# A change to a kernel

A Trainium2 kernel in Tile for eight cores. Each change is traced through the code before it is run; then its result is given, and at the end why.

## The inputs

From the reference program:

~~~python
kernel_name = 'mk_audio_tower_d1_tok_aud1d512_r4_1fe26c'
~~~

The reference program's inputs, by name, type and shape, before any split over the cores:

~~~text
x: bfloat16 [64, 5000]
L0_tok_weight: bfloat16 [16, 5000, 128]
L0_tok_bias: bfloat16 [16, 128]
L0_tok_mask: bfloat16 [5000, 128]
L0_attn_gamma: bfloat16 [128]
L0_attn_w_qkv: bfloat16 [128, 1536]
L0_attn_b_qkv: bfloat16 [1536]
L0_attn_w_a: bfloat16 [128, 512]
L0_attn_b_a: bfloat16 [512]
L0_attn_w_out: bfloat16 [512, 128]
L0_attn_b_out: bfloat16 [128]
L0_ffn_Ws: bfloat16 [128, 8]
L0_ffn_bs: bfloat16 [8]
L0_ffn_W1: bfloat16 [8, 128, 512]
L0_ffn_b1: bfloat16 [8, 512]
L0_ffn_W2: bfloat16 [8, 512, 128]
L0_ffn_b2: bfloat16 [8, 128]
~~~

## The kernel

This version passes the check below.

~~~python
import concourse.bass as bass
import concourse.tile as tile
from concourse import mybir
from concourse.masks import make_identity
BF = mybir.dt.bfloat16
F32 = mybir.dt.float32
U32 = mybir.dt.uint32
ALU = mybir.AluOpType
ACTF = mybir.ActivationFunctionType
PSUM = bass.MemoryType.PSUM
ALL = [list(range(8))]
G8 = ("core_a", "core_b", "hbm")
CH = 5
NQ = 125
QA = 112
E = 16
B = 64
T = 128
GROUPS = (3, 3, 3, 3, 2, 1, 1)
def input_shard_spec():
    return {
        "x": (None, G8),
        "L0_tok_weight": (None, G8, None),
        "L0_tok_mask": (G8, None),
    }
def after(tc, dma, inst, why):
    tc.add_manual_dep(dma.ins, inst.ins.name,
                      mybir.DependencyInfo(mybir.DependencyClass.Sync, mybir.DependencyReason.DATA), reason=why)
def kernel(tc, ins, outs):
    nc = tc.nc
    x, W, mask = ins["x"], ins["L0_tok_weight"], ins["L0_tok_mask"]
    out = outs[0]
    W1, W2 = ins["L0_ffn_W1"], ins["L0_ffn_W2"]
    flat = "p a b -> p (a b)"
    with tc.sbuf_pool(name="sb", bufs=1) as sb, tc.tile_pool(name="ps", bufs=1, space=PSUM) as ps:
        xs = sb.tile([B, NQ * CH], BF, name="xs")
        nc.sync.dma_start(out=xs[:], in_=x[:, :])
        mk = sb.tile([128, CH * 128], BF, name="mk")
        mview = mask[:, :].rearrange("(q c) p -> q (c p)", c=CH)
        nc.sync.dma_start(out=mk[:QA], in_=mview[:QA])
        nc.scalar.dma_start(out=mk[QA:NQ], in_=mview[QA:])
        wv = W[:, :, :].rearrange("e (q c) p -> q e (c p)", c=CH)
        wt = sb.tile([128, E, CH * 128], BF, name="wt")
        nc.scalar.dma_start(out=wt[QA:NQ], in_=wv[QA:])
        e0 = 0
        for n in GROUPS:
            nc.sync.dma_start(out=wt[:QA, e0:e0 + n], in_=wv[:QA, e0:e0 + n])
            e0 += n
        wa = sb.tile([128, 512], BF, name="wa")
        nc.sync.dma_start(out=wa[:], in_=ins["L0_attn_w_a"][:, :])
        wqkv = sb.tile([128, 1536], BF, name="wqkv")
        nc.sync.dma_start(out=wqkv[:], in_=ins["L0_attn_w_qkv"][:, :])
        rows = sb.tile([1, 1536 + 512 + 128 + 8 + 128], BF, name="rows")
        off = {}
        o = 0
        for nm, n in (("L0_attn_b_qkv", 1536), ("L0_attn_b_a", 512), ("L0_attn_b_out", 128),
                      ("L0_ffn_bs", 8), ("L0_attn_gamma", 128)):
            nc.gpsimd.dma_start(out=rows[:, o:o + n], in_=ins[nm][:].unsqueeze(0))
            off[nm] = o
            o += n
        def row(nm, a, n):
            return rows[:, off[nm] + a:off[nm] + a + n]
        tb = sb.tile([E, 128], BF, name="tb")
        nc.gpsimd.dma_start(out=tb[:], in_=ins["L0_tok_bias"][:, :])
        wsr = sb.tile([128, 8], BF, name="wsr")
        nc.gpsimd.dma_start(out=wsr[:], in_=ins["L0_ffn_Ws"][:, :])
        b1 = sb.tile([8, 512], BF, name="b1")
        nc.gpsimd.dma_start(out=b1[:], in_=ins["L0_ffn_b1"][:, :])
        b2 = sb.tile([8, 128], BF, name="b2")
        nc.gpsimd.dma_start(out=b2[:], in_=ins["L0_ffn_b2"][:, :])
        ident = sb.tile([128, 128], BF, name="ident")
        make_identity(nc, ident[:])
        warm = sb.tile([128, 1], F32, name="warm")
        one1 = sb.tile([128, 1], F32, name="one1")
        nc.vector.memset(one1[:], 1.0)
        nc.scalar.activation(out=warm[:], in_=one1[:], func=ACTF.Sqrt)
        cm = sb.tile([128, 4, 16], BF, name="cm")
        nc.gpsimd.memset(cm[:], 1.0)
        for g in range(2):
            v = cm[g * 64:(g + 1) * 64]
            nc.gpsimd.affine_select(out=v, in_=v, compare_op=ALU.is_ge, fill=0.0, base=0,
                                    pattern=[[16, 4], [1, 16]], channel_multiplier=-1)
            nc.gpsimd.affine_select(out=v, in_=v, compare_op=ALU.is_ge, fill=0.0, base=0,
                                    pattern=[[-16, 4], [0, 16]], channel_multiplier=1)
        ones = sb.tile([1, 128], BF, name="ones")
        nc.gpsimd.memset(ones[:], 1.0)
        sel = sb.tile([E, 8, E], BF, name="sel")
        nc.gpsimd.tensor_copy(out=sel[:], in_=ident[:E, :E].unsqueeze(1).to_broadcast([E, 8, E]))
        d0 = sb.tile([128, 16, 16], F32, name="d0")
        nc.gpsimd.memset(d0[:], 1.0)
        nc.gpsimd.memset(d0[:, :, 0:1], 0.0)
        epsb = sb.tile([128, 1], F32, name="epsb")
        nc.gpsimd.memset(epsb[:], 1e-5)
        cen = sb.tile([128, 128], BF, name="cen")
        nc.gpsimd.tensor_scalar(out=cen[:], in0=ident[:], scalar1=-1.0 / 128.0, scalar2=None, op0=ALU.add)
        io8 = sb.tile([128, 8], F32, name="io8")
        nc.gpsimd.iota(io8[:], pattern=[[1, 8]], base=0, channel_multiplier=0,
                       allow_small_or_imprecise_dtypes=True)
        dia = sb.tile([128, 8, 128], BF, name="dia")
        nc.gpsimd.memset(dia[:], -1.0)
        for e in range(8):
            nc.gpsimd.affine_select(out=dia[:, e], in_=dia[:, e], compare_op=ALU.not_equal, fill=float(e), base=0,
                                    pattern=[[-1, 128]], channel_multiplier=1)
        onesq = sb.tile([128, 128], BF, name="onesq")
        nc.gpsimd.memset(onesq[:], 1.0)
        xtp = ps.tile([128, CH, B], BF, name="xtp", tag="b0")
        xv = xs[:].rearrange("b (q c) -> b c q", c=CH)
        for c in range(CH):
            nc.tensor.transpose(xtp[:NQ, c], xv[:, c], ident[:B, :B])
        xt = sb.tile([128, CH, B], BF, name="xt")
        nc.vector.tensor_copy(out=xt[:NQ], in_=xtp[:NQ])
        hp = [ps.tile([128, 8, B], F32, name=f"hp{i}", tag=f"b{1 + i}") for i in range(2)]
        e0 = 0
        for gi, n in enumerate(GROUPS):
            wm = sb.tile([128, n, CH * 128], BF, name=f"wm{gi}")
            nc.vector.tensor_tensor(out=wm[:NQ], in0=wt[:NQ, e0:e0 + n],
                                    in1=mk[:NQ].unsqueeze(1).to_broadcast([NQ, n, CH * 128]), op=ALU.mult)
            for k in range(n):
                e = e0 + k
                for c in range(CH):
                    nc.tensor.matmul(hp[e // 8][:, e % 8], wm[:NQ, k, c * 128:(c + 1) * 128], xt[:NQ, c],
                                     start=(e % 8 == 0 and c == 0), stop=(e % 8 == 7 and c == CH - 1),
                                     skip_group_check=True)
            e0 += n
        mine = sb.tile([128, B, E], BF, name="mine")
        recv = sb.tile([128, 8 * T], BF, name="recv")
        nc.scalar.copy(out=mine[:, :, 0:8].rearrange("p b e -> p e b"), in_=hp[0][:])
        nc.scalar.copy(out=mine[:, :B // 2, 8:].rearrange("p b e -> p e b"), in_=hp[1][:, :, :B // 2])
        nc.vector.tensor_copy(out=mine[:, B // 2:, 8:].rearrange("p b e -> p e b"), in_=hp[1][:, :, B // 2:])
        with tc.collective(replica_groups=ALL, shared_outs=[recv[:]], sems=1) as cc:
            (rs,) = cc.sems
            inc = cc.remote_dma_broadcast_einops(recv[:], mine[:].rearrange("p b e -> p (b e)"), remote_sem=rs,
                                                 rearrange="R p (S t) -> S p (R t)")
            cc.wait_inc(rs, inc, acquire=[recv[:]])
        qp = ps.tile([128, 4, 128], F32, name="qp", tag="b3")
        kp = ps.tile([128, 4, 128], F32, name="kp", tag="b4")
        ap_ = ps.tile([128, 4, 128], F32, name="ap_", tag="b5")
        vp = ps.tile([128, 512], F32, name="vp", tag="b6")
        for pt, nm, base in ((ap_, "L0_attn_b_a", 0), (kp, "L0_attn_b_qkv", 512), (qp, "L0_attn_b_qkv", 0)):
            for c in range(4):
                nc.tensor.matmul(pt[:, c], row(nm, base + c * 128, 128), ones[:], start=(c == 0), stop=False,
                                 skip_group_check=True)
        nc.tensor.matmul(vp[:], ones[:], row("L0_attn_b_qkv", 1024, 512), start=True, stop=False)
        gp = ps.tile([128, 32], F32, name="gp", tag="b0")
        nc.tensor.matmul(gp[:, 0:1], row("L0_attn_gamma", 0, 128), ones[:, :1], start=True, stop=False,
                         skip_group_check=True)
        nc.tensor.matmul(gp[:, 8:16], ones[:], row("L0_ffn_bs", 0, 8), start=False, stop=False, skip_group_check=True)
        nc.tensor.matmul(gp[:, 16:24], cen[:], wsr[:], start=False, stop=True, skip_group_check=True)
        gam = sb.tile([128, 1], F32, name="gam")
        nc.vector.tensor_copy(out=gam[:], in_=gp[:, 0:1])
        bsb = sb.tile([128, 8], F32, name="bsb")
        nc.vector.tensor_copy(out=bsb[:], in_=gp[:, 8:16])
        wsc = sb.tile([128, 8], BF, name="wsc")
        nc.vector.tensor_copy(out=wsc[:], in_=gp[:, 16:24])
        h = ps.tile([128, 128], F32, name="h", tag="b7")
        nc.tensor.matmul(h[:], sel[:].rearrange("k a b -> k (a b)"), tb[:], start=True, stop=False)
        for r in range(8):
            nc.tensor.matmul(h[:], recv[:, r * T:(r + 1) * T], ident[:], start=False, stop=(r == 7))
        st = sb.tile([128, 6], F32, name="st")
        mv = sb.tile([128, 2], F32, name="mv")
        bn1 = nc.vector.bn_stats(out=st[:], in_=h[:])
        nc.vector.bn_aggr(out=mv[:], in_=st[:])
        cv = sb.tile([128, 1], F32, name="cv")
        nc.vector.tensor_scalar(out=cv[:], in0=mv[:, 1:2], scalar1=1e-5 * 1e-24 / 128.0, scalar2=None, op0=ALU.max)
        sd = sb.tile([128, 1], F32, name="sd")
        nc.scalar.activation(out=sd[:], in_=cv[:], func=ACTF.Sqrt)
        sc = sb.tile([128, 1], F32, name="sc")
        nc.vector.reciprocal(out=sc[:], in_=sd[:])
        warm2 = sb.tile([128, 1], F32, name="warm2")
        nc.scalar.activation(out=warm2[:], in_=sd[:], func=ACTF.Ln)
        xh = sb.tile([128, 128], BF, name="xh")
        nc.vector.tensor_scalar(out=xh[:], in0=h[:], scalar1=mv[:, 0:1], scalar2=sc[:],
                                op0=ALU.subtract, op1=ALU.mult)
        xhp = ps.tile([128, 128], BF, name="xhp", tag="b0")
        nc.tensor.transpose(xhp[:], xh[:], ident[:])
        xT = sb.tile([128, 128], BF, name="xT")
        nc.vector.tensor_scalar(out=xT[:], in0=xhp[:], scalar1=gam[:], scalar2=None, op0=ALU.mult)
        wo = sb.tile([128, 4, 128], BF, name="wo")
        after(tc, nc.sync.dma_start(out=wo[:], in_=ins["L0_attn_w_out"][:, :].rearrange("(c p) d -> p c d", p=128)),
              bn1, "behind the exchange")
        w1 = sb.tile([128, 8, 512], BF, name="w1")
        w2 = sb.tile([128, 8, 4, 128], BF, name="w2")
        w1v = W1[:, :, :].rearrange("e d f -> d e f")
        w2v = W2[:, :, :].rearrange("e (p c) d -> p e c d", c=4)
        for i in range(2):
            after(tc, nc.sync.dma_start(out=w1[:, i * 4:(i + 1) * 4], in_=w1v[:, i * 4:(i + 1) * 4]),
                  bn1, "behind the exchange")
        for i in range(2):
            after(tc, nc.sync.dma_start(out=w2[:, i * 4:(i + 1) * 4], in_=w2v[:, i * 4:(i + 1) * 4]),
                  bn1, "behind the exchange")
        for c in range(4):
            nc.tensor.matmul(ap_[:, c], wa[:, c * 128:(c + 1) * 128], xT[:], start=False, stop=(c == 3),
                             skip_group_check=True)
        for c in range(4):
            nc.tensor.matmul(kp[:, c], wqkv[:, 512 + c * 128:512 + (c + 1) * 128], xT[:], start=False, stop=(c == 3),
                             skip_group_check=True)
        for c in range(4):
            nc.tensor.matmul(qp[:, c], wqkv[:, c * 128:(c + 1) * 128], xT[:], start=False, stop=(c == 3),
                             skip_group_check=True)
        nc.tensor.matmul(vp[:], xT[:], wqkv[:, 1024:1536], start=False, stop=True)
        nc.tensor.matmul(h[:], ones[:], row("L0_attn_b_out", 0, 128), start=False, stop=False, skip_group_check=True)
        u = sb.tile([128, 4, 128], F32, name="u")
        uc = sb.tile([128, 4, 128], F32, name="uc")
        la = sb.tile([128, 4, 128], F32, name="la")
        L = sb.tile([128, 4, 128], F32, name="L")
        ac = sb.tile([128, 4, 128], F32, name="ac")
        ai = sb.tile([128, 4, 128], F32, name="ai")
        qs = sb.tile([128, 4, 128], BF, name="qs")
        ks = sb.tile([128, 4, 128], BF, name="ks")
        vs = sb.tile([128, 512], BF, name="vs")
        HALF = [slice(0, 2), slice(2, 4)]
        for s in HALF:
            nc.scalar.activation(out=u[:, s], in_=ap_[:, s], func=ACTF.Exp, scale=-1.0)
            nc.vector.tensor_scalar(out=uc[:, s], in0=u[:, s], scalar1=1e10 - 1.0, scalar2=None, op0=ALU.min)
            nc.scalar.activation(out=la[:, s], in_=uc[:, s], func=ACTF.Ln, bias=1.0)
            nc.vector.tensor_tensor_scan(out=L[:, s].rearrange(flat), data0=d0[:].rearrange(flat),
                                         data1=la[:, s].rearrange(flat), initial=0.0, op0=ALU.mult, op1=ALU.add)
        nc.scalar.copy(out=vs[:], in_=vp[:])
        for s in HALF:
            nc.scalar.activation(out=ac[:, s], in_=L[:, s], func=ACTF.Exp, scale=-1.0)
            nc.scalar.activation(out=ai[:, s], in_=L[:, s], func=ACTF.Exp)
            nc.vector.scalar_tensor_tensor(out=qs[:, s], in0=qp[:, s], scalar=0.125, in1=ac[:, s],
                                           op0=ALU.mult, op1=ALU.mult)
            nc.vector.scalar_tensor_tensor(out=ks[:, s], in0=ai[:, s], scalar=1e8, in1=kp[:, s],
                                           op0=ALU.min, op1=ALU.mult)
        cmv = cm[:].rearrange(flat).unsqueeze(1).to_broadcast([128, 4, 64])
        at = []
        for par in range(2):
            s = ps.tile([128, 4, 64], F32, name=f"s{par}", tag=f"b{1 + par}")
            lo = par * 64
            for c in range(4):
                for g in range(2):
                    tk = slice(g * 64, (g + 1) * 64)
                    nc.tensor.matmul(s[tk, c], ks[lo:lo + 64, c, tk], qs[lo:lo + 64, c, tk], start=True, stop=True)
            a = sb.tile([128, 4, 64], BF, name=f"at{par}")
            nc.vector.tensor_tensor(out=a[:], in0=s[:], in1=cmv, op=ALU.mult)
            at.append(a)
        os_ = sb.tile([128, 4, 128], BF, name="os_")
        for g in range(2):
            tk = slice(g * 64, (g + 1) * 64)
            op_ = ps.tile([128, 4, 64], F32, name=f"op{g}", tag=f"b{3 + g}")
            for c in range(4):
                for par in range(2):
                    hd = 2 * c + par
                    nc.tensor.matmul(op_[par * 64:(par + 1) * 64, c], vs[tk, hd * 64:(hd + 1) * 64], at[par][tk, c],
                                     start=True, stop=True)
            if g == 0:
                nc.scalar.copy(out=os_[:, :, tk], in_=op_[:])
            else:
                nc.vector.tensor_copy(out=os_[:, :, tk], in_=op_[:])
        for c in range(4):
            nc.tensor.matmul(h[:], os_[:, c], wo[:, c], start=False, stop=(c == 3), skip_group_check=True)
        hb = sb.tile([128, 128], BF, name="hb")
        nc.scalar.copy(out=hb[:], in_=h[:])
        st2 = sb.tile([128, 6], F32, name="st2")
        mv2 = sb.tile([128, 2], F32, name="mv2")
        nc.vector.bn_stats(out=st2[:], in_=h[:])
        nc.vector.bn_aggr(out=mv2[:], in_=st2[:])
        ln2 = sb.tile([128, 1], F32, name="ln2")
        nc.scalar.activation(out=ln2[:], in_=mv2[:, 1:2], func=ACTF.Ln, bias=epsb[:])
        rs2 = sb.tile([128, 1], F32, name="rs2")
        nc.scalar.activation(out=rs2[:], in_=ln2[:], func=ACTF.Exp, scale=-0.5)
        warm3 = sb.tile([128, 1], F32, name="warm3")
        nc.scalar.activation(out=warm3[:], in_=rs2[:], func=ACTF.Gelu)
        hTp = ps.tile([128, 128], BF, name="hTp", tag="b0")
        nc.tensor.transpose(hTp[:], hb[:], ident[:])
        hT = sb.tile([128, 128], BF, name="hT")
        nc.vector.tensor_copy(out=hT[:], in_=hTp[:])
        rl = ps.tile([128, 8], F32, name="rl", tag="b5")
        nc.tensor.matmul(rl[:], hT[:], wsc[:], start=True, stop=True)
        lgs = sb.tile([128, 8], F32, name="lgs")
        nc.vector.scalar_tensor_tensor(out=lgs[:], in0=rl[:], scalar=rs2[:], in1=bsb[:], op0=ALU.mult, op1=ALU.add)
        m8 = sb.tile([128, 8], F32, name="m8")
        nc.vector.max(out=m8[:], in_=lgs[:])
        i8 = sb.tile([128, 8], U32, name="i8")
        nc.vector.max_index(out=i8[:], in_max=m8[:], in_values=lgs[:])
        idf = sb.tile([128, 1], F32, name="idf")
        nc.vector.tensor_copy(out=idf[:], in_=i8[:, 0:1])
        x2 = sb.tile([128, 128], BF, name="x2")
        nc.vector.tensor_scalar(out=x2[:], in0=h[:], scalar1=mv2[:, 0:1], scalar2=rs2[:],
                                op0=ALU.subtract, op1=ALU.mult)
        D = sb.tile([128, 8, 128], BF, name="D")
        nc.vector.tensor_scalar(out=D[:], in0=dia[:], scalar1=idf[:], scalar2=None, op0=ALU.is_equal)
        ohb = sb.tile([128, 8], BF, name="ohb")
        nc.vector.tensor_scalar(out=ohb[:], in0=io8[:], scalar1=idf[:], scalar2=None, op0=ALU.is_equal)
        xm = sb.tile([128, 8, 128], BF, name="xm")
        for i in range(2):
            xmp = ps.tile([128, 512], F32, name=f"xmp{i}", tag=f"b{1 + i}")
            nc.tensor.matmul(xmp[:], x2[:], D[:, i * 4:(i + 1) * 4].rearrange(flat), start=True, stop=True)
            if i == 0:
                nc.vector.tensor_copy(out=xm[:, i * 4:(i + 1) * 4].rearrange(flat), in_=xmp[:])
            else:
                nc.scalar.copy(out=xm[:, i * 4:(i + 1) * 4].rearrange(flat), in_=xmp[:])
        ohp = ps.tile([8, 128], BF, name="ohp", tag="b0")
        nc.tensor.transpose(ohp[:], ohb[:], ident[:])
        ohT = sb.tile([8, 128], BF, name="ohT")
        nc.vector.tensor_copy(out=ohT[:], in_=ohp[:])
        obc = sb.tile([128, 8, 128], BF, name="obc")
        for i in range(2):
            obp = ps.tile([128, 512], F32, name=f"obp{i}", tag=f"b{3 + i}")
            nc.tensor.matmul(obp[:], onesq[:], D[:, i * 4:(i + 1) * 4].rearrange(flat), start=True, stop=True)
            if i == 0:
                nc.vector.tensor_copy(out=obc[:, i * 4:(i + 1) * 4].rearrange(flat), in_=obp[:])
            else:
                nc.scalar.copy(out=obc[:, i * 4:(i + 1) * 4].rearrange(flat), in_=obp[:])
        y = ps.tile([128, 128], F32, name="y", tag="b1")
        gts = []
        for c in range(4):
            zp = ps.tile([128, 128], F32, name=f"zp{c}", tag=f"b{5 + c % 2}")
            for e in range(8):
                nc.tensor.matmul(zp[:], w1[:, e, bass.ds(c, 128, step=4)], xm[:, e], start=(e == 0), stop=False)
            nc.tensor.matmul(zp[:], b1[:, bass.ds(c, 128, step=4)], ohT[:], start=False, stop=True)
            gt_ = sb.tile([128, 128], BF, name=f"g{c}")
            nc.scalar.activation(out=gt_[:], in_=zp[:], func=ACTF.Gelu)
            gm = sb.tile([128, 8, 128], BF, name=f"gm{c}")
            nc.vector.tensor_tensor(out=gm[:], in0=obc[:], in1=gt_[:].unsqueeze(1).to_broadcast([128, 8, 128]), op=ALU.mult)
            gts.append(gm)
        nc.tensor.matmul(y[:], ohT[:], b2[:], start=True, stop=False)
        for c in range(4):
            for e in range(8):
                nc.tensor.matmul(y[:], gts[c][:, e], w2[:, e, c], start=False, stop=(c == 3 and e == 7))
        sh = sb.tile([128, 8], F32, name="sh")
        nc.vector.tensor_scalar(out=sh[:], in0=lgs[:], scalar1=m8[:, 0:1], scalar2=None, op0=ALU.subtract)
        th = sb.tile([128, 8], F32, name="th")
        nc.scalar.activation(out=th[:], in_=sh[:], func=ACTF.Tanh, scale=0.5)
        den = sb.tile([128, 8], F32, name="den")
        nc.vector.tensor_scalar(out=den[:], in0=th[:], scalar1=-1.0, scalar2=1.0, op0=ALU.mult, op1=ALU.add)
        rden = sb.tile([128, 8], F32, name="rden")
        nc.vector.reciprocal(out=rden[:], in_=den[:])
        ex = sb.tile([128, 8], F32, name="ex")
        nc.vector.scalar_tensor_tensor(out=ex[:], in0=th[:], scalar=1.0, in1=rden[:], op0=ALU.add, op1=ALU.mult)
        ssum = sb.tile([128, 1], F32, name="ssum")
        nc.vector.tensor_reduce(out=ssum[:], in_=ex[:], axis=mybir.AxisListType.X, op=ALU.add)
        pm = sb.tile([128, 1], F32, name="pm")
        nc.vector.reciprocal(out=pm[:], in_=ssum[:])
        h2s = sb.tile([128, 128], F32, name="h2s")
        nc.scalar.copy(out=h2s[:], in_=h[:])
        fin = sb.tile([128, 128], BF, name="fin")
        nc.vector.scalar_tensor_tensor(out=fin[:], in0=y[:], scalar=pm[:], in1=h2s[:], op0=ALU.mult, op1=ALU.add)
        allr = sb.tile([128, 8 * 128], BF, name="allr")
        with tc.collective(replica_groups=ALL, shared_outs=[allr[:]], sems=1) as cc:
            (rs,) = cc.sems
            inc = cc.remote_dma_broadcast_einops(allr[:], fin[:], remote_sem=rs,
                                                 repeat="R (a b) p -> S (R a) (b p)", sizes={"b": 8})
            cc.wait_inc(rs, inc, acquire=[allr[:]])
        nc.sync.dma_start(out=out[:, :, :].rearrange("b e p -> (b e p)").rearrange("(q f) -> q f", q=128), in_=allr[:])
~~~

## The check

Each version is built for the chip and then run in the instruction-level simulator with its race detector on. The run must end, and the outputs must be finite and agree with the reference within bounds. A version can fail by a data race, a semaphore race, a deadlock, NaN or inf, wrong values, a read of memory that it has not written, or a refusal by the build. The simulator fills memory that was never written with NaN and refuses most reads of bytes that still belong to an earlier tile. Tile gives a tile its slot at its first write; tiles of one tag take their slots in the order in which the code first writes them, while other ready work may be reordered; a deadlock over slots is found when the kernel is built.

## Change 1, to the kernel above

~~~diff
--- before.py
+++ after.py
@@ -16,7 +16,8 @@
 E = 16
 B = 64
 T = 128
-GROUPS = (3, 3, 3, 3, 2, 1, 1)
+GROUPS = (1, 3, 3, 3, 3, 1, 1, 1)
+BANKS = ((0, 8), (8, 14), (14, 16))
 def input_shard_spec():
     return {
         "x": (None, G8),
@@ -33,14 +34,15 @@
     W1, W2 = ins["L0_ffn_W1"], ins["L0_ffn_W2"]
     flat = "p a b -> p (a b)"
     with tc.sbuf_pool(name="sb", bufs=1) as sb, tc.tile_pool(name="ps", bufs=1, space=PSUM) as ps:
+        nc.scalar.preload_act_table_set("natural_log_exp_and_others")
+        wv = W[:, :, :].rearrange("e (q c) p -> q e (c p)", c=CH)
+        mview = mask[:, :].rearrange("(q c) p -> q (c p)", c=CH)
+        wt = sb.tile([128, E, CH * 128], BF, name="wt")
+        mk = sb.tile([128, CH * 128], BF, name="mk")
         xs = sb.tile([B, NQ * CH], BF, name="xs")
-        nc.sync.dma_start(out=xs[:], in_=x[:, :])
-        mk = sb.tile([128, CH * 128], BF, name="mk")
-        mview = mask[:, :].rearrange("(q c) p -> q (c p)", c=CH)
+        nc.scalar.dma_start(out=xs[:], in_=x[:, :])
         nc.sync.dma_start(out=mk[:QA], in_=mview[:QA])
         nc.scalar.dma_start(out=mk[QA:NQ], in_=mview[QA:])
-        wv = W[:, :, :].rearrange("e (q c) p -> q e (c p)", c=CH)
-        wt = sb.tile([128, E, CH * 128], BF, name="wt")
         nc.scalar.dma_start(out=wt[QA:NQ], in_=wv[QA:])
         e0 = 0
         for n in GROUPS:
@@ -50,49 +52,48 @@
         nc.sync.dma_start(out=wa[:], in_=ins["L0_attn_w_a"][:, :])
         wqkv = sb.tile([128, 1536], BF, name="wqkv")
         nc.sync.dma_start(out=wqkv[:], in_=ins["L0_attn_w_qkv"][:, :])
+        tb = sb.tile([E, 128], BF, name="tb")
+        nc.scalar.dma_start(out=tb[:], in_=ins["L0_tok_bias"][:, :])
         rows = sb.tile([1, 1536 + 512 + 128 + 8 + 128], BF, name="rows")
         off = {}
         o = 0
         for nm, n in (("L0_attn_b_qkv", 1536), ("L0_attn_b_a", 512), ("L0_attn_b_out", 128),
                       ("L0_ffn_bs", 8), ("L0_attn_gamma", 128)):
-            nc.gpsimd.dma_start(out=rows[:, o:o + n], in_=ins[nm][:].unsqueeze(0))
+            nc.scalar.dma_start(out=rows[:, o:o + n], in_=ins[nm][:].unsqueeze(0))
             off[nm] = o
             o += n
         def row(nm, a, n):
             return rows[:, off[nm] + a:off[nm] + a + n]
-        tb = sb.tile([E, 128], BF, name="tb")
-        nc.gpsimd.dma_start(out=tb[:], in_=ins["L0_tok_bias"][:, :])
         wsr = sb.tile([128, 8], BF, name="wsr")
-        nc.gpsimd.dma_start(out=wsr[:], in_=ins["L0_ffn_Ws"][:, :])
+        nc.scalar.dma_start(out=wsr[:], in_=ins["L0_ffn_Ws"][:, :])
         b1 = sb.tile([8, 512], BF, name="b1")
-        nc.gpsimd.dma_start(out=b1[:], in_=ins["L0_ffn_b1"][:, :])
+        nc.scalar.dma_start(out=b1[:], in_=ins["L0_ffn_b1"][:, :])
         b2 = sb.tile([8, 128], BF, name="b2")
-        nc.gpsimd.dma_start(out=b2[:], in_=ins["L0_ffn_b2"][:, :])
+        nc.scalar.dma_start(out=b2[:], in_=ins["L0_ffn_b2"][:, :])
         ident = sb.tile([128, 128], BF, name="ident")
         make_identity(nc, ident[:])
-        warm = sb.tile([128, 1], F32, name="warm")
-        one1 = sb.tile([128, 1], F32, name="one1")
-        nc.vector.memset(one1[:], 1.0)
-        nc.scalar.activation(out=warm[:], in_=one1[:], func=ACTF.Sqrt)
-        cm = sb.tile([128, 4, 16], BF, name="cm")
-        nc.gpsimd.memset(cm[:], 1.0)
-        for g in range(2):
-            v = cm[g * 64:(g + 1) * 64]
-            nc.gpsimd.affine_select(out=v, in_=v, compare_op=ALU.is_ge, fill=0.0, base=0,
-                                    pattern=[[16, 4], [1, 16]], channel_multiplier=-1)
-            nc.gpsimd.affine_select(out=v, in_=v, compare_op=ALU.is_ge, fill=0.0, base=0,
-                                    pattern=[[-16, 4], [0, 16]], channel_multiplier=1)
         ones = sb.tile([1, 128], BF, name="ones")
         nc.gpsimd.memset(ones[:], 1.0)
         sel = sb.tile([E, 8, E], BF, name="sel")
         nc.gpsimd.tensor_copy(out=sel[:], in_=ident[:E, :E].unsqueeze(1).to_broadcast([E, 8, E]))
-        d0 = sb.tile([128, 16, 16], F32, name="d0")
-        nc.gpsimd.memset(d0[:], 1.0)
-        nc.gpsimd.memset(d0[:, :, 0:1], 0.0)
+        cen = sb.tile([128, 128], BF, name="cen")
+        nc.gpsimd.tensor_scalar(out=cen[:], in0=ident[:], scalar1=-1.0 / 128.0, scalar2=None, op0=ALU.add)
+        avg = sb.tile([128, 128], BF, name="avg")
+        nc.gpsimd.memset(avg[:], 1.0 / 128.0)
+        tiny = sb.tile([128, 1], F32, name="tiny")
+        nc.gpsimd.memset(tiny[:], 1e-36)
         epsb = sb.tile([128, 1], F32, name="epsb")
         nc.gpsimd.memset(epsb[:], 1e-5)
-        cen = sb.tile([128, 128], BF, name="cen")
-        nc.gpsimd.tensor_scalar(out=cen[:], in0=ident[:], scalar1=-1.0 / 128.0, scalar2=None, op0=ALU.add)
+        tri = sb.tile([128, 8, 16], BF, name="tri")
+        nc.gpsimd.memset(tri[:], 1.0)
+        nc.gpsimd.affine_select(out=tri[:], in_=tri[:], compare_op=ALU.is_ge, fill=0.0, base=0,
+                                pattern=[[16, 8], [1, 16]], channel_multiplier=-1)
+        nc.gpsimd.affine_select(out=tri[:], in_=tri[:], compare_op=ALU.is_ge, fill=0.0, base=0,
+                                pattern=[[-16, 8], [0, 16]], channel_multiplier=1)
+        cm = sb.tile([128, 64], BF, name="cm")
+        trif = tri[:].rearrange(flat)
+        for g in range(2):
+            nc.gpsimd.tensor_copy(out=cm[g * 64:(g + 1) * 64], in_=trif[g * 64:(g + 1) * 64, g * 64:(g + 1) * 64])
         io8 = sb.tile([128, 8], F32, name="io8")
         nc.gpsimd.iota(io8[:], pattern=[[1, 8]], base=0, channel_multiplier=0,
                        allow_small_or_imprecise_dtypes=True)
@@ -101,96 +102,100 @@
         for e in range(8):
             nc.gpsimd.affine_select(out=dia[:, e], in_=dia[:, e], compare_op=ALU.not_equal, fill=float(e), base=0,
                                     pattern=[[-1, 128]], channel_multiplier=1)
-        onesq = sb.tile([128, 128], BF, name="onesq")
-        nc.gpsimd.memset(onesq[:], 1.0)
         xtp = ps.tile([128, CH, B], BF, name="xtp", tag="b0")
         xv = xs[:].rearrange("b (q c) -> b c q", c=CH)
         for c in range(CH):
             nc.tensor.transpose(xtp[:NQ, c], xv[:, c], ident[:B, :B])
         xt = sb.tile([128, CH, B], BF, name="xt")
         nc.vector.tensor_copy(out=xt[:NQ], in_=xtp[:NQ])
-        hp = [ps.tile([128, 8, B], F32, name=f"hp{i}", tag=f"b{1 + i}") for i in range(2)]
+        hp = [ps.tile([128, b - a, B], F32, name=f"hp{i}", tag=t)
+              for i, ((a, b), t) in enumerate(zip(BANKS, ("b1", "b2", "b3")))]
+        mine = sb.tile([128, B, E], BF, name="mine")
+        recv = sb.tile([128, 8 * T], BF, name="recv")
         e0 = 0
+        bk = 0
         for gi, n in enumerate(GROUPS):
             wm = sb.tile([128, n, CH * 128], BF, name=f"wm{gi}")
-            nc.vector.tensor_tensor(out=wm[:NQ], in0=wt[:NQ, e0:e0 + n],
-                                    in1=mk[:NQ].unsqueeze(1).to_broadcast([NQ, n, CH * 128]), op=ALU.mult)
             for k in range(n):
                 e = e0 + k
+                nc.vector.tensor_tensor(out=wm[:NQ, k], in0=wt[:NQ, e], in1=mk[:NQ], op=ALU.mult)
+                a, b = BANKS[bk]
                 for c in range(CH):
-                    nc.tensor.matmul(hp[e // 8][:, e % 8], wm[:NQ, k, c * 128:(c + 1) * 128], xt[:NQ, c],
-                                     start=(e % 8 == 0 and c == 0), stop=(e % 8 == 7 and c == CH - 1),
+                    nc.tensor.matmul(hp[bk][:, e - a], wm[:NQ, k, c * 128:(c + 1) * 128], xt[:NQ, c],
+                                     start=(e == a and c == 0), stop=(e == b - 1 and c == CH - 1),
                                      skip_group_check=True)
+                if e == b - 1:
+                    dst = mine[:, :, a:b].rearrange("p b e -> p e b")
+                    if bk < 2:
+                        nc.scalar.copy(out=dst, in_=hp[bk][:])
+                    else:
+                        nc.vector.tensor_copy(out=dst, in_=hp[bk][:])
+                    bk += 1
             e0 += n
-        mine = sb.tile([128, B, E], BF, name="mine")
-        recv = sb.tile([128, 8 * T], BF, name="recv")
-        nc.scalar.copy(out=mine[:, :, 0:8].rearrange("p b e -> p e b"), in_=hp[0][:])
-        nc.scalar.copy(out=mine[:, :B // 2, 8:].rearrange("p b e -> p e b"), in_=hp[1][:, :, :B // 2])
-        nc.vector.tensor_copy(out=mine[:, B // 2:, 8:].rearrange("p b e -> p e b"), in_=hp[1][:, :, B // 2:])
         with tc.collective(replica_groups=ALL, shared_outs=[recv[:]], sems=1) as cc:
             (rs,) = cc.sems
             inc = cc.remote_dma_broadcast_einops(recv[:], mine[:].rearrange("p b e -> p (b e)"), remote_sem=rs,
                                                  rearrange="R p (S t) -> S p (R t)")
             cc.wait_inc(rs, inc, acquire=[recv[:]])
+        bt = sb.tile([128, 128], BF, name="bt")
+        btp = ps.tile([128, 128], F32, name="btp", tag="b5")
+        nc.tensor.matmul(btp[:], tb[:], sel[:].rearrange("k a b -> k (a b)"), start=True, stop=True)
+        nc.scalar.copy(out=bt[:], in_=btp[:])
+        gp = ps.tile([128, 17], F32, name="gp", tag="b0")
+        nc.tensor.matmul(gp[:, 0:1], row("L0_attn_gamma", 0, 128), ones[:, :1], start=True, stop=False,
+                         skip_group_check=True)
+        nc.tensor.matmul(gp[:, 1:9], ones[:], row("L0_ffn_bs", 0, 8), start=False, stop=False, skip_group_check=True)
+        nc.tensor.matmul(gp[:, 9:17], cen[:], wsr[:], start=False, stop=True, skip_group_check=True)
+        gps = sb.tile([128, 17], F32, name="gps")
+        nc.scalar.copy(out=gps[:], in_=gp[:, 0:17])
+        gam = gps[:, 0:1]
+        bsb = gps[:, 1:9]
+        wsc = sb.tile([128, 2, 8], BF, name="wsc")
+        nc.gpsimd.tensor_copy(out=wsc[:, 0], in_=gps[:, 9:17])
+        nc.gpsimd.tensor_tensor(out=wsc[:, 1], in0=gps[:, 9:17], in1=wsc[:, 0], op=ALU.subtract)
         qp = ps.tile([128, 4, 128], F32, name="qp", tag="b3")
         kp = ps.tile([128, 4, 128], F32, name="kp", tag="b4")
-        ap_ = ps.tile([128, 4, 128], F32, name="ap_", tag="b5")
         vp = ps.tile([128, 512], F32, name="vp", tag="b6")
-        for pt, nm, base in ((ap_, "L0_attn_b_a", 0), (kp, "L0_attn_b_qkv", 512), (qp, "L0_attn_b_qkv", 0)):
-            for c in range(4):
-                nc.tensor.matmul(pt[:, c], row(nm, base + c * 128, 128), ones[:], start=(c == 0), stop=False,
-                                 skip_group_check=True)
+        az = ps.tile([128, 512], F32, name="az", tag="b1")
         nc.tensor.matmul(vp[:], ones[:], row("L0_attn_b_qkv", 1024, 512), start=True, stop=False)
-        gp = ps.tile([128, 32], F32, name="gp", tag="b0")
-        nc.tensor.matmul(gp[:, 0:1], row("L0_attn_gamma", 0, 128), ones[:, :1], start=True, stop=False,
-                         skip_group_check=True)
-        nc.tensor.matmul(gp[:, 8:16], ones[:], row("L0_ffn_bs", 0, 8), start=False, stop=False, skip_group_check=True)
-        nc.tensor.matmul(gp[:, 16:24], cen[:], wsr[:], start=False, stop=True, skip_group_check=True)
-        gam = sb.tile([128, 1], F32, name="gam")
-        nc.vector.tensor_copy(out=gam[:], in_=gp[:, 0:1])
-        bsb = sb.tile([128, 8], F32, name="bsb")
-        nc.vector.tensor_copy(out=bsb[:], in_=gp[:, 8:16])
-        wsc = sb.tile([128, 8], BF, name="wsc")
-        nc.vector.tensor_copy(out=wsc[:], in_=gp[:, 16:24])
-        h = ps.tile([128, 128], F32, name="h", tag="b7")
-        nc.tensor.matmul(h[:], sel[:].rearrange("k a b -> k (a b)"), tb[:], start=True, stop=False)
-        for r in range(8):
-            nc.tensor.matmul(h[:], recv[:, r * T:(r + 1) * T], ident[:], start=False, stop=(r == 7))
-        st = sb.tile([128, 6], F32, name="st")
-        mv = sb.tile([128, 2], F32, name="mv")
-        bn1 = nc.vector.bn_stats(out=st[:], in_=h[:])
-        nc.vector.bn_aggr(out=mv[:], in_=st[:])
-        cv = sb.tile([128, 1], F32, name="cv")
-        nc.vector.tensor_scalar(out=cv[:], in0=mv[:, 1:2], scalar1=1e-5 * 1e-24 / 128.0, scalar2=None, op0=ALU.max)
-        sd = sb.tile([128, 1], F32, name="sd")
-        nc.scalar.activation(out=sd[:], in_=cv[:], func=ACTF.Sqrt)
-        sc = sb.tile([128, 1], F32, name="sc")
-        nc.vector.reciprocal(out=sc[:], in_=sd[:])
-        warm2 = sb.tile([128, 1], F32, name="warm2")
-        nc.scalar.activation(out=warm2[:], in_=sd[:], func=ACTF.Ln)
-        xh = sb.tile([128, 128], BF, name="xh")
-        nc.vector.tensor_scalar(out=xh[:], in0=h[:], scalar1=mv[:, 0:1], scalar2=sc[:],
-                                op0=ALU.subtract, op1=ALU.mult)
-        xhp = ps.tile([128, 128], BF, name="xhp", tag="b0")
-        nc.tensor.transpose(xhp[:], xh[:], ident[:])
+        for c in range(4):
+            nc.tensor.matmul(kp[:, c], row("L0_attn_b_qkv", 512 + c * 128, 128), ones[:], start=(c == 0), stop=False,
+                             skip_group_check=True)
+        nc.tensor.matmul(az[:], ones[:], row("L0_attn_b_a", 0, 512), start=True, stop=False)
+        for c in range(4):
+            nc.tensor.matmul(qp[:, c], row("L0_attn_b_qkv", c * 128, 128), ones[:], start=(c == 0), stop=False,
+                             skip_group_check=True)
+        blocks = [bt[:]] + [recv[:, r * T:(r + 1) * T] for r in range(8)]
+        hc = ps.tile([128, 128], F32, name="hc", tag="b5")
+        for i, blk in enumerate(blocks):
+            red = nc.tensor.matmul(hc[:], cen[:], blk, start=(i == 0), stop=(i == 8))
+        sq = sb.tile([128, 128], BF, name="sq")
+        nc.scalar.activation(out=sq[:], in_=hc[:], func=ACTF.Square)
+        gh = sb.tile([128, 128], F32, name="gh")
+        nc.vector.tensor_scalar(out=gh[:], in0=hc[:], scalar1=gam, scalar2=None, op0=ALU.mult)
+        var = ps.tile([128, 128], F32, name="var", tag="b0")
+        nc.tensor.matmul(var[:], avg[:], sq[:], start=True, stop=True)
+        lv = sb.tile([128, 128], F32, name="lv")
+        nc.scalar.activation(out=lv[:], in_=var[:], func=ACTF.Ln, bias=tiny[:])
+        sbc = sb.tile([128, 128], F32, name="sbc")
+        nc.scalar.activation(out=sbc[:], in_=lv[:], func=ACTF.Exp, scale=-0.5)
         xT = sb.tile([128, 128], BF, name="xT")
-        nc.vector.tensor_scalar(out=xT[:], in0=xhp[:], scalar1=gam[:], scalar2=None, op0=ALU.mult)
+        nc.vector.scalar_tensor_tensor(out=xT[:], in0=sbc[:], scalar=(1e-5 * 1e-24 / 128.0) ** -0.5, in1=gh[:],
+                                       op0=ALU.min, op1=ALU.mult)
         wo = sb.tile([128, 4, 128], BF, name="wo")
         after(tc, nc.sync.dma_start(out=wo[:], in_=ins["L0_attn_w_out"][:, :].rearrange("(c p) d -> p c d", p=128)),
-              bn1, "behind the exchange")
+              red, "behind the exchange")
         w1 = sb.tile([128, 8, 512], BF, name="w1")
         w2 = sb.tile([128, 8, 4, 128], BF, name="w2")
         w1v = W1[:, :, :].rearrange("e d f -> d e f")
         w2v = W2[:, :, :].rearrange("e (p c) d -> p e c d", c=4)
         for i in range(2):
             after(tc, nc.sync.dma_start(out=w1[:, i * 4:(i + 1) * 4], in_=w1v[:, i * 4:(i + 1) * 4]),
-                  bn1, "behind the exchange")
+                  red, "behind the exchange")
         for i in range(2):
             after(tc, nc.sync.dma_start(out=w2[:, i * 4:(i + 1) * 4], in_=w2v[:, i * 4:(i + 1) * 4]),
-                  bn1, "behind the exchange")
-        for c in range(4):
-            nc.tensor.matmul(ap_[:, c], wa[:, c * 128:(c + 1) * 128], xT[:], start=False, stop=(c == 3),
-                             skip_group_check=True)
+                  red, "behind the exchange")
+        nc.tensor.matmul(az[:], xT[:], wa[:], start=False, stop=True)
         for c in range(4):
             nc.tensor.matmul(kp[:, c], wqkv[:, 512 + c * 128:512 + (c + 1) * 128], xT[:], start=False, stop=(c == 3),
                              skip_group_check=True)
@@ -198,35 +203,45 @@
             nc.tensor.matmul(qp[:, c], wqkv[:, c * 128:(c + 1) * 128], xT[:], start=False, stop=(c == 3),
                              skip_group_check=True)
         nc.tensor.matmul(vp[:], xT[:], wqkv[:, 1024:1536], start=False, stop=True)
+        h = ps.tile([128, 128], F32, name="h", tag="b7")
+        hT = ps.tile([128, 128], F32, name="hT", tag="b0")
+        for i, blk in enumerate(blocks):
+            nc.tensor.matmul(h[:], blk, ident[:], start=(i == 0), stop=False, skip_group_check=True)
+            nc.tensor.matmul(hT[:], ident[:], blk, start=(i == 0), stop=False, skip_group_check=True)
         nc.tensor.matmul(h[:], ones[:], row("L0_attn_b_out", 0, 128), start=False, stop=False, skip_group_check=True)
-        u = sb.tile([128, 4, 128], F32, name="u")
-        uc = sb.tile([128, 4, 128], F32, name="uc")
-        la = sb.tile([128, 4, 128], F32, name="la")
-        L = sb.tile([128, 4, 128], F32, name="L")
+        nc.tensor.matmul(hT[:], row("L0_attn_b_out", 0, 128), ones[:], start=False, stop=False, skip_group_check=True)
+        u = sb.tile([128, 512], BF, name="u")
+        uc = sb.tile([128, 512], BF, name="uc")
+        la = sb.tile([128, 512], BF, name="la")
+        L = ps.tile([128, 4, 128], F32, name="L", tag="b2")
         ac = sb.tile([128, 4, 128], F32, name="ac")
         ai = sb.tile([128, 4, 128], F32, name="ai")
         qs = sb.tile([128, 4, 128], BF, name="qs")
         ks = sb.tile([128, 4, 128], BF, name="ks")
         vs = sb.tile([128, 512], BF, name="vs")
-        HALF = [slice(0, 2), slice(2, 4)]
-        for s in HALF:
-            nc.scalar.activation(out=u[:, s], in_=ap_[:, s], func=ACTF.Exp, scale=-1.0)
-            nc.vector.tensor_scalar(out=uc[:, s], in0=u[:, s], scalar1=1e10 - 1.0, scalar2=None, op0=ALU.min)
-            nc.scalar.activation(out=la[:, s], in_=uc[:, s], func=ACTF.Ln, bias=1.0)
-            nc.vector.tensor_tensor_scan(out=L[:, s].rearrange(flat), data0=d0[:].rearrange(flat),
-                                         data1=la[:, s].rearrange(flat), initial=0.0, op0=ALU.mult, op1=ALU.add)
-        nc.scalar.copy(out=vs[:], in_=vp[:])
-        for s in HALF:
+        for i in range(2):
+            f = slice(i * 256, (i + 1) * 256)
+            nc.scalar.activation(out=u[:, f], in_=az[:, f], func=ACTF.Exp, scale=-1.0)
+            nc.vector.tensor_scalar(out=uc[:, f], in0=u[:, f], scalar1=1e10 - 1.0, scalar2=None, op0=ALU.min)
+        for i in range(2):
+            f = slice(i * 256, (i + 1) * 256)
+            nc.scalar.activation(out=la[:, f], in_=uc[:, f], func=ACTF.Ln, bias=1.0)
+            for c in (2 * i, 2 * i + 1):
+                nc.tensor.matmul(L[:, c], la[:, c * 128:(c + 1) * 128], trif, start=(c == 0), stop=(c == 3),
+                                 skip_group_check=True)
+        for i in range(2):
+            s = slice(2 * i, 2 * i + 2)
+            nc.scalar.activation(out=ai[:, s], in_=L[:, s], func=ACTF.Exp)
+            nc.vector.scalar_tensor_tensor(out=ks[:, s], in0=ai[:, s], scalar=1e8, in1=kp[:, s],
+                                           op0=ALU.min, op1=ALU.mult)
             nc.scalar.activation(out=ac[:, s], in_=L[:, s], func=ACTF.Exp, scale=-1.0)
-            nc.scalar.activation(out=ai[:, s], in_=L[:, s], func=ACTF.Exp)
             nc.vector.scalar_tensor_tensor(out=qs[:, s], in0=qp[:, s], scalar=0.125, in1=ac[:, s],
                                            op0=ALU.mult, op1=ALU.mult)
-            nc.vector.scalar_tensor_tensor(out=ks[:, s], in0=ai[:, s], scalar=1e8, in1=kp[:, s],
-                                           op0=ALU.min, op1=ALU.mult)
-        cmv = cm[:].rearrange(flat).unsqueeze(1).to_broadcast([128, 4, 64])
+        nc.scalar.copy(out=vs[:], in_=vp[:])
+        cmv = cm[:].unsqueeze(1).to_broadcast([128, 4, 64])
         at = []
         for par in range(2):
-            s = ps.tile([128, 4, 64], F32, name=f"s{par}", tag=f"b{1 + par}")
+            s = ps.tile([128, 4, 64], F32, name=f"s{par}", tag=("b1", "b5")[par])
             lo = par * 64
             for c in range(4):
                 for g in range(2):
@@ -250,75 +265,77 @@
                 nc.vector.tensor_copy(out=os_[:, :, tk], in_=op_[:])
         for c in range(4):
             nc.tensor.matmul(h[:], os_[:, c], wo[:, c], start=False, stop=(c == 3), skip_group_check=True)
-        hb = sb.tile([128, 128], BF, name="hb")
-        nc.scalar.copy(out=hb[:], in_=h[:])
+        for c in range(4):
+            nc.tensor.matmul(hT[:], wo[:, c], os_[:, c], start=False, stop=(c == 3), skip_group_check=True)
         st2 = sb.tile([128, 6], F32, name="st2")
         mv2 = sb.tile([128, 2], F32, name="mv2")
         nc.vector.bn_stats(out=st2[:], in_=h[:])
         nc.vector.bn_aggr(out=mv2[:], in_=st2[:])
         ln2 = sb.tile([128, 1], F32, name="ln2")
+        rs2 = sb.tile([128, 1], F32, name="rs2")
+        hh = sb.tile([128, 128], BF, name="hh")
+        hl = sb.tile([128, 128], BF, name="hl")
+        nc.scalar.copy(out=hh[:], in_=hT[:])
         nc.scalar.activation(out=ln2[:], in_=mv2[:, 1:2], func=ACTF.Ln, bias=epsb[:])
-        rs2 = sb.tile([128, 1], F32, name="rs2")
         nc.scalar.activation(out=rs2[:], in_=ln2[:], func=ACTF.Exp, scale=-0.5)
-        warm3 = sb.tile([128, 1], F32, name="warm3")
-        nc.scalar.activation(out=warm3[:], in_=rs2[:], func=ACTF.Gelu)
-        hTp = ps.tile([128, 128], BF, name="hTp", tag="b0")
-        nc.tensor.transpose(hTp[:], hb[:], ident[:])
-        hT = sb.tile([128, 128], BF, name="hT")
-        nc.vector.tensor_copy(out=hT[:], in_=hTp[:])
+        nc.vector.tensor_tensor(out=hl[:], in0=hT[:], in1=hh[:], op=ALU.subtract)
         rl = ps.tile([128, 8], F32, name="rl", tag="b5")
-        nc.tensor.matmul(rl[:], hT[:], wsc[:], start=True, stop=True)
+        nc.tensor.matmul(rl[:], hh[:], wsc[:, 0], start=True, stop=False)
+        nc.tensor.matmul(rl[:], hh[:], wsc[:, 1], start=False, stop=False)
+        nc.tensor.matmul(rl[:], hl[:], wsc[:, 0], start=False, stop=True)
         lgs = sb.tile([128, 8], F32, name="lgs")
-        nc.vector.scalar_tensor_tensor(out=lgs[:], in0=rl[:], scalar=rs2[:], in1=bsb[:], op0=ALU.mult, op1=ALU.add)
+        nc.vector.scalar_tensor_tensor(out=lgs[:], in0=rl[:], scalar=rs2[:], in1=bsb, op0=ALU.mult, op1=ALU.add)
         m8 = sb.tile([128, 8], F32, name="m8")
         nc.vector.max(out=m8[:], in_=lgs[:])
         i8 = sb.tile([128, 8], U32, name="i8")
         nc.vector.max_index(out=i8[:], in_max=m8[:], in_values=lgs[:])
         idf = sb.tile([128, 1], F32, name="idf")
         nc.vector.tensor_copy(out=idf[:], in_=i8[:, 0:1])
+        nmr = sb.tile([128, 1], F32, name="nmr")
+        nc.gpsimd.tensor_scalar(out=nmr[:], in0=mv2[:, 0:1], scalar1=rs2[:], scalar2=-1.0, op0=ALU.mult, op1=ALU.mult)
         x2 = sb.tile([128, 128], BF, name="x2")
-        nc.vector.tensor_scalar(out=x2[:], in0=h[:], scalar1=mv2[:, 0:1], scalar2=rs2[:],
-                                op0=ALU.subtract, op1=ALU.mult)
+        nc.scalar.activation(out=x2[:], in_=h[:], func=ACTF.Identity, scale=rs2[:], bias=nmr[:])
+        nc.scalar.preload_act_table(ACTF.Gelu)
         D = sb.tile([128, 8, 128], BF, name="D")
-        nc.vector.tensor_scalar(out=D[:], in0=dia[:], scalar1=idf[:], scalar2=None, op0=ALU.is_equal)
+        xm = sb.tile([128, 8, 128], BF, name="xm")
+        for i in range(2):
+            ee = slice(i * 4, (i + 1) * 4)
+            nc.vector.tensor_scalar(out=D[:, ee], in0=dia[:, ee], scalar1=idf[:], scalar2=None, op0=ALU.is_equal)
+            xmp = ps.tile([128, 512], F32, name=f"xmp{i}", tag=f"b{1 + i}")
+            nc.tensor.matmul(xmp[:], x2[:], D[:, ee].rearrange(flat), start=True, stop=True)
+            if i == 0:
+                nc.scalar.copy(out=xm[:, ee].rearrange(flat), in_=xmp[:])
+            else:
+                nc.vector.tensor_copy(out=xm[:, ee].rearrange(flat), in_=xmp[:])
         ohb = sb.tile([128, 8], BF, name="ohb")
-        nc.vector.tensor_scalar(out=ohb[:], in0=io8[:], scalar1=idf[:], scalar2=None, op0=ALU.is_equal)
-        xm = sb.tile([128, 8, 128], BF, name="xm")
-        for i in range(2):
-            xmp = ps.tile([128, 512], F32, name=f"xmp{i}", tag=f"b{1 + i}")
-            nc.tensor.matmul(xmp[:], x2[:], D[:, i * 4:(i + 1) * 4].rearrange(flat), start=True, stop=True)
-            if i == 0:
-                nc.vector.tensor_copy(out=xm[:, i * 4:(i + 1) * 4].rearrange(flat), in_=xmp[:])
-            else:
-                nc.scalar.copy(out=xm[:, i * 4:(i + 1) * 4].rearrange(flat), in_=xmp[:])
+        nc.gpsimd.tensor_scalar(out=ohb[:], in0=io8[:], scalar1=idf[:], scalar2=None, op0=ALU.is_equal)
         ohp = ps.tile([8, 128], BF, name="ohp", tag="b0")
         nc.tensor.transpose(ohp[:], ohb[:], ident[:])
         ohT = sb.tile([8, 128], BF, name="ohT")
         nc.vector.tensor_copy(out=ohT[:], in_=ohp[:])
-        obc = sb.tile([128, 8, 128], BF, name="obc")
-        for i in range(2):
-            obp = ps.tile([128, 512], F32, name=f"obp{i}", tag=f"b{3 + i}")
-            nc.tensor.matmul(obp[:], onesq[:], D[:, i * 4:(i + 1) * 4].rearrange(flat), start=True, stop=True)
-            if i == 0:
-                nc.vector.tensor_copy(out=obc[:, i * 4:(i + 1) * 4].rearrange(flat), in_=obp[:])
-            else:
-                nc.scalar.copy(out=obc[:, i * 4:(i + 1) * 4].rearrange(flat), in_=obp[:])
-        y = ps.tile([128, 128], F32, name="y", tag="b1")
+        zs = [ps.tile([128, 128], F32, name=f"z{c}", tag=f"b{3 + c}") for c in range(4)]
+        for c in range(4):
+            for e in range(4):
+                nc.tensor.matmul(zs[c][:], w1[:, e, bass.ds(c, 128, step=4)], xm[:, e], start=(e == 0), stop=False)
         gts = []
         for c in range(4):
-            zp = ps.tile([128, 128], F32, name=f"zp{c}", tag=f"b{5 + c % 2}")
-            for e in range(8):
-                nc.tensor.matmul(zp[:], w1[:, e, bass.ds(c, 128, step=4)], xm[:, e], start=(e == 0), stop=False)
-            nc.tensor.matmul(zp[:], b1[:, bass.ds(c, 128, step=4)], ohT[:], start=False, stop=True)
+            nc.tensor.matmul(zs[c][:], b1[:, bass.ds(c, 128, step=4)], ohT[:], start=False, stop=False)
+            for e in range(4, 8):
+                nc.tensor.matmul(zs[c][:], w1[:, e, bass.ds(c, 128, step=4)], xm[:, e], start=False, stop=(e == 7))
             gt_ = sb.tile([128, 128], BF, name=f"g{c}")
-            nc.scalar.activation(out=gt_[:], in_=zp[:], func=ACTF.Gelu)
-            gm = sb.tile([128, 8, 128], BF, name=f"gm{c}")
-            nc.vector.tensor_tensor(out=gm[:], in0=obc[:], in1=gt_[:].unsqueeze(1).to_broadcast([128, 8, 128]), op=ALU.mult)
-            gts.append(gm)
+            nc.scalar.activation(out=gt_[:], in_=zs[c][:], func=ACTF.Gelu)
+            gts.append(gt_)
+        y = ps.tile([128, 128], F32, name="y", tag="b0")
         nc.tensor.matmul(y[:], ohT[:], b2[:], start=True, stop=False)
-        for c in range(4):
-            for e in range(8):
-                nc.tensor.matmul(y[:], gts[c][:, e], w2[:, e, c], start=False, stop=(c == 3 and e == 7))
+        ya = [ps.tile([128, 4, 128], F32, name=f"ya{i}", tag=f"b{1 + i}") for i in range(2)]
+        yb = sb.tile([128, 8, 128], BF, name="yb")
+        for i, c in ((0, 0), (0, 1), (0, 2), (1, 0), (1, 1), (1, 2), (0, 3), (1, 3)):
+            nc.tensor.matmul(ya[i][:], gts[c][:], w2[:, i * 4:(i + 1) * 4, c], start=(c == 0), stop=(c == 3))
+        for i in range(2):
+            nc.scalar.copy(out=yb[:, i * 4:i * 4 + 2], in_=ya[i][:, 0:2])
+            nc.vector.tensor_copy(out=yb[:, i * 4 + 2:i * 4 + 4], in_=ya[i][:, 2:4])
+        for e in range(8):
+            nc.tensor.matmul(y[:], D[:, e], yb[:, e], start=False, stop=(e == 7))
         sh = sb.tile([128, 8], F32, name="sh")
         nc.vector.tensor_scalar(out=sh[:], in0=lgs[:], scalar1=m8[:, 0:1], scalar2=None, op0=ALU.subtract)
         th = sb.tile([128, 8], F32, name="th")
~~~

### Trace

1. The diff, in order:
 - `GROUPS` becomes eight groups and `BANKS` is new.
 - An ACT table preload is added; `xs`, `tb`, `rows`, `wsr`, `b1`, `b2` load from ACT.
 - `warm`, `one1`, `d0`, `onesq` go; `avg`, `tiny`, `tri` come; `cm` becomes [128,64].
 - `hp` becomes three tiles (b1, b2, b3), copied out to `mine` inside the loop.
 - After the exchange: `btp` (b5), `gps`, a two-part `wsc`, `az` (b1), `hc` (b5), `var` (b0), `sbc`, `xT`; the DMA edges hang on `red`.
 - `h` (b7) and a PSUM `hT` (b0) are built from `blocks`; `L` (b2) becomes a matmul; `s1` moves to b5.
 - Router on `hh`/`hl`; `x2` on ACT; `nmr`, `ohb` on GpSimd; `zs` in b3 to b6; `ya` in b1 and b2; `y` in b0.

2. Groups. 1+3+3+3+3+1+1+1 = 16, so the `wt` DMAs cover e=0..15. Trip e=0: bk=0, a=0, `start` at c=0. Trip e=7: `e == b - 1`, hp[0] [128,8,64] is copied to `mine[:, :, 0:8]`, bk=1. Trip e=8 (middle of a group of three): a=8, column 0 of hp[1], `start`. Trip e=13: column 5, stop, `mine[:, :, 8:14]`. Trips 14 and 15: hp[2] columns 0 and 1, then `mine[:, :, 14:16]`; bk=3 is never used as an index. Every element of `mine` is written before the collective reads it.

3. Does one `start` per bank suffice? By the Trainium skill's PSUM page the first matmul clears the bits of the whole 2 KiB bank on the quadrants it writes, and later columns with clear bits overwrite. Each hp has its own tag and bank, so no second `start` falls into an open group. The same holds for `gp`, `kp`, `qp` and `L`, whose only `start` is on the first column issued. Closed.

4. Moved loads. All the moved ones are plain same-dtype copies, legal from ACT. `row` reads `rows` through `off`, still filled by the same loop before use.

5. Masks. `tri` keeps 1 where 16a+b-p >= 0 and p >= 16a, which means column t' is in p's block of 16 and t' >= p. `cm` for g takes rows and columns g*64..g*64+63, the same mask as the old per-half pattern. GpSimd reads and writes only SBUF here.

6. Orientation of `bt`. lhsT `tb` [16,128] and rhs `sel` [16,128] give [d,t] = bias[t mod 16, d], like a recv block [d,t]. `h` adds blk^T, `hT` adds blk, and `hc` adds cen^T blk. `cen` has 127/128 and -1/128, both exact in bf16, so `hc` is h centred over d.

7. Norm. `avg` is exactly 1/128, so `var` holds the variance of token t on every partition. For var=0, Ln(1e-36) is about -82.9, Exp gives 1e18, and `ALU.min` caps it at 3.58e15, the old floor's inverse root. No inf arises. Squares rounded to bf16 average over 128 terms, leaving a relative error far below bf16. `gam` is a [128,1] F32 slice of `gps`, whose 17 columns are 1+8+8 written.

8. `wsc` parts. Part 0 is bf16 of the centred weights, and part 1 is the F32 value minus part 0. The producer of `gps` is ACT out of PSUM, so GpSimd never touches PSUM. Is the second GpSimd op ordered after the first? Each core reads only its own partitions, and Tile tracks the tile. Closed.

9. Slots, in code order of first writes:
 - b0: xtp, gp, var, hT, ohp, y.
 - b1: hp0, az, s0, xmp0, ya0.
 - b2: hp1, L, xmp1, ya1.
 - b3: hp2, qp, op0, z0.
 - b4: kp, op1, z1.
 - b5: btp, hc, s1, rl, z2.
 - b6: vp, z3. b7: h.

 Does any tile need a successor on its own tag before it can be released? `hc` is released by `sq` and `gh`; `var` by `lv`, before hT; `az` by the two Exp reads, before s0; `L` by `ai`/`ac`, before xmp1; `rl` by `lgs`, on which the z matmuls already depend; `hT` by `hh` and `hl`, on which `ohb` depends. `y` follows the `ohT` copy, and ya0/ya1 follow the `xm` copies. No cycle forms.

10. Is `hT` in b0 long-lived against anything in between? From its first matmul until `hl`, no other b0 tile is first written; ohp comes later. Closed.

11. Gate. `az` is now [t,512]: ones^T·row plus xT^T·wa. `la` [t,ch] as lhsT with `trif` gives L[ch,t'] = the inclusive sum in the block, as the scan did. The c order is 0,1,2,3, with stop at 3. The reads of `L` stand after the matmuls in code, and Tile serializes a bank between engines. Precision: `la` in bf16 is off by up to about 0.2% to 0.4% per term. The PSUM sum is fp32, and q and k use the same rounded terms, so the decay is off by a fraction of a percent for moderate gates. `u` may be large but is capped by `ALU.min` before Ln, as earlier.

12. `s` and `op_`: par=0 and par=1 still have separate banks (b1, b5), so different row tiles never share a bank. The `op_` blocks for g=0 and g=1 keep b3 and b4. The qs/ks layouts are unchanged.

13. Residual. `hT` gets wo[:,c]^T os_[:,c] = [d,t] and the bias as row^T·ones, matching `h`'s transpose. `hl` takes one PSUM input and one SBUF input, legal. `rl` sums hh·w0 + hh·w1 + hl·w0, finer than the old bf16 product, so the argmax should be no worse from this step.

14. `x2` = h·rs2 - mean·rs2 with `nmr` from GpSimd; scale and bias are F32 [128,1] operands. The Gelu preload comes after it. Would the wrong active table corrupt a later function? The Trainium skill states that a compiler pass places a load before each activation that needs one; the two preload helpers themselves are not printed, so nothing rests on them.

15. Experts. `D[p,e,j]` is diagonal with the one-hot. Each z bank: e=0..3, then the b1 term, then e=4..7; start only at e=0, stop at e=7. The groups interleave over four banks, so no `start` disturbs another.

16. `ya[i]` is [128,4,128] F32, exactly 2048 bytes, N=512; w2 slices are [128,4,128]. Order (0,0),(0,1),(0,2),(1,0)...(0,3),(1,3): start at c=0, stop at c=3 in each. It gives all four experts' outputs per token; `D[:, e]` picks the token's expert and `ohT`·b2 adds its bias. yb is written in columns 0:2 and 2:4 for both halves, so all eight are filled before the y matmuls. Unselected experts give finite values times zero.

17. Removed names: `onesq`, `obc`, `d0`, `bn1`, `hb`, `ap_` have no remaining use. The DMA edges to `red` point at a matmul behind the exchange, and no wo/w1/w2 data feeds it, so no loop forms. SBUF shrinks: u, uc, la halve, L leaves, and obc and four gm leave against a 2 KiB yb.

18. Weighing. No race, slot cycle or unwritten read was found. The riskiest new access is `hT` on b0 between `var` and `ohp`, closed by `lv` before it and `hl` before `ohp`. What remains is accuracy: bf16 gates and a changed norm, either of which might flip a routing choice, and the unprinted preload helpers. Both look small; the forecast is a pass.

Verdict before the run: it passes the check (chance of passing: 82 in 100).

### Result

The version passed the check.

## Why change 1 passed

A near version read memory that it had not written, or went out of bounds:

~~~text
concourse.bass_interp.WorkerFailure: Worker process crashed during simulation: 1 (exit code 1), 2 (exit code 1), 3 (exit code 1), 4 (exit code 1), 5 (exit code 1), 6 (exit code 1), 7 (exit code 1), 8 (exit code 1)
Worker 1 raised RuntimeError: Attempt to read data for psum tensor gp_313 (id: 6) accessed memory that's potentially conflicting with
- xtp_184 (line 105, id: 1)
(The other workers' errors are in this exception's `raised`, and on stderr.)
~~~

From that version to this one (the hunks that bear on the fault; one other is left out):

~~~diff
--- before.py
+++ after.py
@@ -142,16 +142,16 @@
         nc.tensor.matmul(btp[:], tb[:], sel[:].rearrange("k a b -> k (a b)"), start=True, stop=True)
         nc.scalar.copy(out=bt[:], in_=btp[:])
-        gp = ps.tile([128, 32], F32, name="gp", tag="b0")
+        gp = ps.tile([128, 17], F32, name="gp", tag="b0")
         nc.tensor.matmul(gp[:, 0:1], row("L0_attn_gamma", 0, 128), ones[:, :1], start=True, stop=False,
                          skip_group_check=True)
-        nc.tensor.matmul(gp[:, 8:16], ones[:], row("L0_ffn_bs", 0, 8), start=False, stop=False, skip_group_check=True)
-        nc.tensor.matmul(gp[:, 16:24], cen[:], wsr[:], start=False, stop=True, skip_group_check=True)
-        gps = sb.tile([128, 24], F32, name="gps")
-        nc.scalar.copy(out=gps[:], in_=gp[:, 0:24])
+        nc.tensor.matmul(gp[:, 1:9], ones[:], row("L0_ffn_bs", 0, 8), start=False, stop=False, skip_group_check=True)
+        nc.tensor.matmul(gp[:, 9:17], cen[:], wsr[:], start=False, stop=True, skip_group_check=True)
+        gps = sb.tile([128, 17], F32, name="gps")
+        nc.scalar.copy(out=gps[:], in_=gp[:, 0:17])
         gam = gps[:, 0:1]
-        bsb = gps[:, 8:16]
+        bsb = gps[:, 1:9]
         wsc = sb.tile([128, 2, 8], BF, name="wsc")
-        nc.gpsimd.tensor_copy(out=wsc[:, 0], in_=gps[:, 16:24])
-        nc.gpsimd.tensor_tensor(out=wsc[:, 1], in0=gps[:, 16:24], in1=wsc[:, 0], op=ALU.subtract)
+        nc.gpsimd.tensor_copy(out=wsc[:, 0], in_=gps[:, 9:17])
+        nc.gpsimd.tensor_tensor(out=wsc[:, 1], in0=gps[:, 9:17], in1=wsc[:, 0], op=ALU.subtract)
         qp = ps.tile([128, 4, 128], F32, name="qp", tag="b3")
         kp = ps.tile([128, 4, 128], F32, name="kp", tag="b4")
~~~

The easiest place to break was the read of `gp` in bank tag `b0`, which held `xtp` before it. The near version copied `gp[:, 0:24]` into `gps`, while its three matmuls wrote columns 0:1, 8:16 and 16:24. Columns 1 to 7 were never written as `gp`, so they still belonged to the earlier tile. The message says so: a read of psum tensor `gp_313` conflicts with `xtp_184`.

The rule comes from the check: most reads of bytes that still belong to an earlier tile are refused, and the read by this `nc.scalar.copy` was.

This version packs the columns. The matmuls write `gp[:, 0:1]`, `gp[:, 1:9]` and `gp[:, 9:17]`, which is 1 + 8 + 8 = 17, and `nc.scalar.copy(out=gps[:], in_=gp[:, 0:17])` reads exactly those. The slices `gps[:, 0:1]`, `gps[:, 1:9]` and `gps[:, 9:17]` follow the same packing.

The kernel before the change had the same gap in its [128, 32] `gp`, but read it with three separate copies, of `gp[:, 0:1]`, `gp[:, 8:16]` and `gp[:, 16:24]`, and so stayed off columns 1 to 7.

One further hunk differs between the two versions and is not printed; the message names only `gp` and `xtp`, and what that hunk does alone is not run.

On a chip. No chip run of this version is shown, and a pass in the simulator leaves that open.

The trace in hindsight. The forecast was right. Step 7 holds the deciding count, "17 columns are 1+8+8 written", but uses it only to vouch for `gam`; step 18 names `hT` in `b0` as the riskiest access, where the near version's run points to the `gp` copy in that bank. Step 9 is short but true in "`hT` by `hh` and `hl`, on which `ohb` depends": `hh` and `hl` release `hT`, and they reach `ohb` through `rl`, `lgs`, `i8` and `idf`. The pass settles the accuracy doubts of step 18 for the test's inputs: bf16 gates and the new norm stay within bounds. Steps 14 and 18 left the preload helpers open, being unprinted; the build and run accepted them.

To carry over. When several narrow copies out of one PSUM tile are merged into one wide copy, check that the writers cover every column of the range read, especially where the tile's bank held another tile before.
